# A change to a kernel

A Trainium2 kernel in raw Bass. Each change is traced through the code before it is run; then its result is given, and at the end why.

## The inputs

The reference program's inputs, by name, type and shape:

~~~text
x: float32 [16, 128, 256]
ctx_768: float32 [16, 128, 192]
mask_BxS_bk0: bool [16, 128]
g_xattn: float32 [1]
g_ffn: float32 [1]
L0_xattn_Wq: float32 [256, 256]
L0_xattn_Wkv: float32 [512, 192]
L0_ffn_w_router: float32 [256, 8]
L0_ffn_fc1_w: float32 [8, 256, 512]
L0_ffn_fc2_w: float32 [8, 256, 256]
L0_ffn_gate_w: float32 [256, 512]
L0_ffn_up_w: float32 [256, 512]
L0_ffn_down_w: float32 [512, 256]
~~~

## The kernel

This version passes the check below. Parts that the changes do not touch are left out, as marked.

~~~python
from contextlib import ExitStack
import numpy as np
import concourse.bass as bass
from concourse import mybir
ALU = mybir.AluOpType
ACT = mybir.ActivationFunctionType
F32 = mybir.dt.float32
F32R = mybir.dt.float32r
BF16 = mybir.dt.bfloat16
I32 = mybir.dt.int32
U32 = mybir.dt.uint32
U8 = mybir.dt.uint8
AX_X = mybir.AxisListType.X
P = 128
HEADS = 16
HD = 16
PIECES = 6
VW = 32
NV = 8
K_ROWS = [(0, 0), (0, 1), (0, 2), (1, 3), (1, 4), (2, 5)]
Q_ROWS = [(0, 0), (0, 3), (0, 5), (1, 1), (1, 4), (2, 2)]
TURN = 8
CLAMPED = "the tables are clamped to this range on the chip"
HEAD = 5
EPS = 1e-5
TWO_ONES = float(np.array([0x3F803F80], np.uint32).view(np.float32)[0])
class Tile:
    def __init__(self, i, c):
        self.i, self.c = i, c
    def n(self, plus=0):
        return self.c + plus if isinstance(self.i, int) else self.i * TURN + (self.c + plus)
# ... lines 32 to 34 left out
    def since(self, first):
        return not isinstance(self.i, int) or self.c >= first
def build_program(nc, x, ctx_t, mask, gates, wq, wk, wv, w_router, fc1, fc2, gate_w, up_w, down_w, out):
    T, D = x.shape
    B = T // P
    G = B // 2
    TG = 2 * P
    HK = P // 2
    E = w_router.shape[2]
    FI = fc1.shape[2] // 2
    ISH = gate_w.shape[2]
    R = T + P
    NULL_ROW = E * R
    NT = (2 * T + E * (P - 1)) // P
    NW = -(-NT // 8)
    ROW = D + 2
    CH = 4
    NCH = B // CH
    NJ = ISH // P
    xs = nc.dram_tensor("dispatched", (NULL_ROW + P, ROW), F32, kind="Internal").ap()
    ys = nc.dram_tensor("expert_rows", (2 * T, D), F32, kind="Internal").ap()
# ... lines 56 to 58 left out
    with ExitStack() as es:
        start = {}
        def sb(name, shape, dt=F32):
            start[name] = (nc.sbuf_base + 31) // 32 * 32
            return es.enter_context(nc.sbuf_tensor(name, shape, dt))
        def over(name, place, shape, words=0):
            return nc.alloc_sbuf_tensor_at(name, shape, F32R, offset=start[place] + 4 * words)
        def sem(name):
            return es.enter_context(nc.semaphore(name))
# ... lines 68 to 86 left out
        xn = work[:, 0:2 * D].rearrange("p (j d) -> p j d", j=2)
        xn_t = work[:, 2 * D:4 * D].rearrange("p (k t) -> p k t", k=2)
        q_rest, k_rest = work[:, 4 * D:6 * D], work[:, 6 * D:8 * D]
        q_pc = work[:, 8 * D:11 * D].bitcast(BF16).rearrange("p (s t) -> p s t", s=3)
        k_pc = work[:, 11 * D:14 * D].bitcast(BF16).rearrange("p (s t) -> p s t", s=3)
# ... lines 92 to 94 left out
        probs = sb("probs", [P, 4, 8, P])
        hid_0 = sb("hid_0", [P, NJ, CH * P])
        sig_0 = sb("sig_0", [P, 2, CH * P])
        ident = sb("ident", [P, P])
        ident_b = sb("ident_b", [P, P], BF16)
        before = sb("before", [P, P], BF16)
        ones_b = sb("ones_b", [P, P], BF16)
# ... lines 102 to 207 left out
        ps = es.enter_context(nc.psum_tensor("ps", [P, 8, 512], F32))
        ps_s = ps[:, 0:2, :].rearrange("p b (h t) -> p (b h) t", h=4)
        ps_t = ps[:, 2:4, :].rearrange("p b (h t) -> p (b h) t", h=4)
        ps_o = ps[:, 4, :]
        ps_kq = ps[:, 5, :]
        ps_q0 = ps[:, 2, :]
        ps_v = ps[:, 6, :]
        ps_c = ps[:, 7, :]
        ps_x = ps_c.rearrange("p (k t) -> p k t", k=2)
# ... lines 217 to 234 left out
        S = {n: sem(n) for n in names}
# ... lines 236 to 245 left out
        k_done, q_done, v_done, v_ok = S["k_done"], S["q_done"], S["v_done"], S["v_ok"]
        k_ok, q_ok = [S["k1_ok"], S["k2_ok"], S["k3_ok"]], [S["q1_ok"], S["q2_ok"], S["q3_ok"]]
        kr_ok, qr_ok, nm_ok = S["kr_ok"], S["qr_ok"], S["nm_ok"]
        g0_done, u0_done, sig_taken, hid0_ok = S["g0_done"], S["u0_done"], S["sig_read"], S["hid0_ok"]
        ctx_in, qst, kst, rows_in, scat = two("ctx_in"), two("qst"), two("kst"), two("rows_in"), two("scat")
        khi = two("khi")
        s_done, max_ok, st_done, probs_ok, pv_done = (four("s_done"), four("max_ok"), four("st_done"),
                                                      four("probs_ok"), four("pv_done"))
# ... lines 254 to 280 left out
        def live(g):
            return 0 <= g < G
        def expert_steps(eng, body, load=None):
            def run(i, c, n):
                values = load(i, c, n) if load else None
                for r in range(n):
                    body(Tile(i, c + r), *([values[r]] if load else []))
# ... lines 288 to 291 left out
            run(0, HEAD + TURN * turns, NT - HEAD - TURN * turns)
        block = es.enter_context(nc.Block())
        def copied(taken, g):
            return 96 + 48 * (g // 2) if taken is kst else 96 * (g // 2 + 1)
        @block.sync
        def _(sp):
            sp.dma_start(x_all[:, 0:2, :], x_view[:, 0:2, :]).then_inc(x_in0, 16)
            def load_ctx(g):
                if g >= 2:
                    sp.wait_ge(k_done, g - 1)
                    sp.wait_ge(v_done, g - 1)
                sp.dma_start(ctx_s[:, g % 2], ctx_t[:, :, TG * g:TG * g + TG]).then_inc(ctx_in[g % 2], 16)
            def stack_free(g):
                if g >= 2:
                    for j in range(2):
                        for h in range(2):
                            sp.wait_ge(st_done[j][h], g - 1)
            def stack_k(g, piece):
                sp.wait_ge(k_ok[piece], g + 1)
                for p, row in K_ROWS:
                    if p == piece and not (g >= 2 and p == 0):
                        sp.dma_start(k_st[row:PIECES * HD:PIECES, g % 2].rearrange("p h t -> p (h t)"),
                                     k_pc[:, p, :]).then_inc(kst[g % 2], 16)
            def stack_q(g, piece):
                sp.wait_ge(q_ok[piece], g + 1)
                for p, row in Q_ROWS:
                    if p == piece:
                        sp.dma_start(q_st[row:PIECES * HD:PIECES, g % 2].rearrange("p h t -> p (h t)"),
                                     q_pc[:, p, :]).then_inc(qst[g % 2], 16)
            def max_rows(g, j):
                sp.wait_ge(maxt_ok[j], g + 1)
                if g >= 2:
                    sp.wait_ge(st_done[j][0], g - 1)
                    sp.wait_ge(st_done[j][1], g - 1)
                sp.dma_start(q_st[PIECES * HD:PIECES * HD + 3, g % 2, :, P * j:P * j + P],
                             mx_t[:, j, :]).then_inc(rows_in[j], 16)
# ... lines 328 to 338 left out
            stack_k(0, 2)
            stack_q(0, 1)
            stack_q(0, 2)
            for s in range(2, G + 3):
                if live(s - 3):
                    max_rows(s - 3, 0)
                if live(s - 2) and s > 2:
                    stack_q(s - 2, 0)
                    stack_q(s - 2, 1)
                    stack_q(s - 2, 2)
# ... lines 349 to 396 left out
        def _(pool):
# ... lines 398 to 421 left out
            def power1(b0, b1, count):
                pool.wait_ge(ln1_var, count)
                nc.gpsimd.tensor_tensor(rs1[:, b0:b1], ve1[:, b0:b1], mhalf[:, b0:b1], ALU.pow).then_inc(rs1_ok, 1)
            def power2(g, j):
                pool.wait_ge(ln2_var[j], g + 1)
                nc.gpsimd.tensor_tensor(rs2[:, g % 2, j:j + 1], ve2[:, g % 2, j:j + 1], mhalf[:, 0:1],
                                        ALU.pow).then_inc(rs2_ok[j], 1)
            def dispatch(g):
                u = g // 2 if g < 6 else g - 3
                if g == units[u][0]:
                    pool.wait_ge(slots_ok, u + 1)
                    pool.wait_ge(w_ok, u + 1)
                    pool.wait_ge(dup_ok[0], units[u][-1] + 1)
                    pool.wait_ge(dup_ok[1], units[u][-1] + 1)
                for m in range(4):
                    if (g, m) == (G - 4, 1):
                        power2(G - 1, 0)
                    if (g, m) == (G - 3, 0):
                        power2(G - 1, 1)
                    nc.gpsimd.indirect_dma_start(
                        xs, bass.IndirectOffsetOnAxis(slot_u[:, g, m:m + 1], 0), rows_of[g][:, m, :], None,
                        bounds_check=NULL_ROW + P - 1, oob_is_err=False).then_inc(scat[u == 1] if g else scat_first, 16)
            def third(g, taken, rest, second, out, ready):
                pool.wait_ge(second, g + 1)
                if g:
                    pool.wait_ge(taken[(g - 1) % 2], copied(taken, g - 1))
                nc.gpsimd.tensor_tensor(out[:, 2, :], rest, out[:, 1, :], ALU.subtract).then_inc(ready, 1)
            def stack_k_high(g):
                pool.wait_ge(k_ok[0], g + 1)
                for j in range(2):
                    for h in range(2):
                        pool.wait_ge(st_done[j][h], g - 1)
                for p, row in K_ROWS:
                    if p == 0:
                        nc.gpsimd.dma_start(k_st[row:PIECES * HD:PIECES, g % 2].rearrange("p h t -> p (h t)"),
                                            k_pc[:, p, :]).then_inc(khi[g % 2], 16)
            power1(0, 2, 1)
            power1(2, 4, 2)
            pool.wait_ge(rs1_ok, 2)
            nc.gpsimd.memset(k_f[PIECES * HD:PIECES * HD + 3, :], TWO_ONES).then_inc(kones_ok, 1)
            pool.wait_ge(kones_ok, 1)
            third(0, kst, k_rest, k_ok[1], k_pc, k_ok[2])
            third(0, qst, q_rest, q_ok[1], q_pc, q_ok[2])
            power1(4, B, 3)
            third(1, kst, k_rest, k_ok[1], k_pc, k_ok[2])
            third(1, qst, q_rest, q_ok[1], q_pc, q_ok[2])
            for s in range(2, G + 2):
                if live(s - 3):
                    power2(s - 3, 0)
                if live(s - 6):
                    dispatch(s - 6)
                if live(s - 3):
                    power2(s - 3, 1)
                if live(s):
                    third(s, kst, k_rest, k_ok[1], k_pc, k_ok[2])
                    stack_k_high(s)
                    third(s, qst, q_rest, q_ok[1], q_pc, q_ok[2])
            dispatch(G - 4)
            dispatch(G - 3)
            dispatch(G - 2)
# ... lines 482 to 508 left out
        def _(sa):
            sa.dma_start(wk_s[:, :, :, :], wk).then_inc(wk_in, 16)
            sa.dma_start(wq_s[:, :, :, :], wq).then_inc(wq_in, 16)
            def load_experts(e):
                sa.dma_start(fc1_s[:, 2 * e:2 * e + 2, :], fc1[:, 2 * e:2 * e + 2, :]).then_inc(fc1_in, 16)
                sa.dma_start(fc2_s[:, 2 * e:2 * e + 2, :], fc2[:, 2 * e:2 * e + 2, :]).then_inc(fc2_in, 16)
            def norm1(g):
                sa.wait_ge(nm_ok, min(g + 1, 3))
                if g:
                    sa.wait_ge(xnt_done, g)
                for j in range(2):
                    b = 2 * g + j
                    nc.scalar.activation(xn[:, j, :], x_all[:, b, :], ACT.Identity, bias=nm1[:, b:b + 1],
                                         scale=rm1[:, b:b + 1]).then_inc(xn_ok, 1)
            def first(g, done, taken, out, ready, whole=ps_kq):
                sa.wait_ge(done, g + 1)
                if g:
                    sa.wait_ge(taken[(g - 1) % 2], copied(taken, g - 1))
                if taken is kst and g >= 3:
                    sa.wait_ge(khi[(g - 1) % 2], 48 * ((g - 1) // 2))
                nc.scalar.activation(out[:, 0, :], whole, ACT.Copy).then_inc(ready, 1)
            def second(g, rest_ok, rest, out, ready):
                sa.wait_ge(rest_ok, g + 1)
                nc.scalar.activation(out[:, 1, :], rest, ACT.Copy).then_inc(ready, 1)
            def normed_t(g):
                sa.wait_ge(xnt_done, g + 1)
                if g:
                    sa.wait_ge(q_done, g)
                nc.scalar.activation(xn_t[:, :, :], ps_v.rearrange("p (k t) -> p k t", k=2),
                                     ACT.Copy).then_inc(xnt_ok, 1)
            def values_in(g):
                sa.wait_ge(v_done, g + 1)
                if g == 0:
                    sa.wait_ge(v_ones_ok, 1)
                    sa.wait_ge(tanh_ok, 1)
                if g >= 2:
                    sa.wait_ge(pv_done[0][1], g - 1)
                    sa.wait_ge(pv_done[1][1], g - 1)
                dst = v_s[:, g % 2].rearrange("p j (h e) -> p j h e", e=VW)[:, :, :, 0:HD]
                nc.scalar.activation(dst, ps_v.rearrange("p (j h e) -> p j h e", j=2, h=HEADS), ACT.Copy,
                                     scale=tg[:, 0:1]).then_inc(v_ok, 1)
            def max_t(g, j):
                sa.wait_ge(maxt_done[j], g + 1)
                if g:
                    sa.wait_ge(rows_in[j], 16 * g)
                nc.scalar.activation(mx_t[:, j, :], ps_m, ACT.Copy).then_inc(maxt_ok[j], 1)
            def exp(g, j, h):
                sa.wait_ge(st_done[j][h], g + 1)
                if g:
                    sa.wait_ge(pv_done[j][h], g)
                nc.scalar.activation(probs[:, 2 * j + h], ps_t, ACT.Exp, scale=HD ** -0.5
                                     ).then_inc(probs_ok[j][h], 1)
            def heads_out(g, j):
                sa.wait_ge(pv_done[j][1], g + 1)
                if j:
                    sa.wait_ge(ot_done[0], g + 1)
                elif g:
                    sa.wait_ge(ot_done[1], g)
                nc.scalar.activation(ot_s[:, :], ps_o, ACT.Copy).then_inc(ot_ok[j], 1)
            def second_row(g, j):
                sa.wait_ge(xn2_ok[j], g + 1)
                nc.scalar.activation(rows_of[g][:, 2 * j + 1, 0:D], rows_of[g][:, 2 * j, 0:D],
                                     ACT.Copy).then_inc(dup_ok[j], 1)
            def tokens_t(g):
                sa.wait_ge(x2t_done, g + 1)
                nc.scalar.activation(xt_all[:, :, TG * g:TG * g + TG], ps_x, ACT.Copy).then_inc(xt_ok, 1)
            def second_score(g):
                if g not in ended:
                    return
                n = 2 * len(units[ended[g]])
                sa.wait_ge(dif_ok, ended[g] + 1)
                nc.scalar.activation(ex[:, 0:n, :], dif[:, 0:n, :], ACT.Exp).then_inc(ex_ok, 1)
# ... lines 581 to 593 left out
            norm1(0)
            normed_t(0)
            norm1(1)
            first(0, k_done, kst, k_pc, k_ok[0])
            second(0, kr_ok, k_rest, k_pc, k_ok[1])
            first(0, q_done, qst, q_pc, q_ok[0], ps_q0)
            second(0, qr_ok, q_rest, q_pc, q_ok[1])
            sa.wait_ge(q_ok[0], 1)
            for p, row in Q_ROWS:
                if p == 0:
                    sa.dma_start(q_st[row:PIECES * HD:PIECES, 0].rearrange("p h t -> p (h t)"),
                                 q_pc[:, p, :]).then_inc(qst[0], 16)
            values_in(0)
            normed_t(1)
            for s in range(2, G + 2):
                if live(s - 4):
                    exp(s - 4, 1, 1)
                if live(s - 5):
                    tokens_t(s - 5)
                if live(s - 2) and s > 2:
                    first(s - 2, q_done, qst, q_pc, q_ok[0])
                if live(s - 3):
                    max_t(s - 3, 0)
                if live(s - 2) and s > 2:
                    values_in(s - 2)
                    second(s - 2, qr_ok, q_rest, q_pc, q_ok[1])
                if live(s - 5):
                    second_row(s - 5, 0)
                if live(s - 4):
                    heads_out(s - 4, 1)
                if live(s - 1) and s > 2:
                    normed_t(s - 1)
                if live(s) and s > 2:
                    norm1(s)
                if live(s - 3):
                    exp(s - 3, 0, 0)
                    max_t(s - 3, 1)
                if live(s - 1):
                    first(s - 1, k_done, kst, k_pc, k_ok[0])
                if s == 2:
                    norm1(s)
                if live(s - 3):
                    exp(s - 3, 0, 1)
                if s == G + 1:
                    tanh_0(0)
                if live(s - 3):
                    heads_out(s - 3, 0)
                    exp(s - 3, 1, 0)
                if live(s - 1):
                    second(s - 1, kr_ok, k_rest, k_pc, k_ok[1])
                if live(s - 5):
                    second_score(s - 5)
                    second_row(s - 5, 1)
# ... lines 647 to 759 left out
        def _(ve):
            links = [0]
            def link(ins):
                links[0] += 1
                ins.then_inc(dve_link, 1)
                ve.wait_ge(dve_link, links[0])
# ... lines 766 to 770 left out
            nc.vector.memset(ones_r[:, :], 1.0).then_inc(const_ok, 1)
            nc.vector.memset(ones_b[:, :], 1.0).then_inc(const_ok, 1)
            nc.vector.memset(cum[:, :], 0.0).then_inc(cum_ok, 1)
            def stats(b0, b1):
                for b in range(b0, b1):
                    nc.vector.bn_stats(st1[:, b, :], x_all[:, b, :]).then_inc(dve_link, 1)
                links[0] += b1 - b0
                ve.wait_ge(dve_link, links[0])
                for b in range(b0, b1):
                    nc.vector.bn_aggr(mv1[:, b, :], st1[:, b, :]).then_inc(dve_link, 1)
                links[0] += b1 - b0
                ve.wait_ge(dve_link, links[0])
                nc.vector.tensor_scalar(ve1[:, b0:b1], mv1[:, b0:b1, 1], EPS, None, ALU.add).then_inc(ln1_var, 1)
            def first_norm(b0, b1, count):
                ve.wait_ge(rs1_ok, count)
                link(nc.vector.tensor_tensor(rm1[:, b0:b1], rs1[:, b0:b1], mask_f[:, b0:b1], ALU.mult))
                nc.vector.scalar_tensor_tensor(nm1[:, b0:b1], mv1[:, b0:b1, 0], -1.0, rm1[:, b0:b1],
                                               ALU.mult, ALU.mult).then_inc(nm_ok, 1)
# ... lines 789 to 792 left out
            def times_0(j):
                ve.wait_ge(sig_taken, j + 1)
                ve.wait_ge(u0_done, j + 1)
                nc.vector.scalar_tensor_tensor(hid_a[:, j, :], sig_a[:, :], 0.5, ps[:, BANKS_0[1], :],
                                               ALU.mult, ALU.mult).then_inc(hid0_ok, 1)
            def rest(g, whole, high, low, last, out, ready):
                ve.wait_ge(high, g + 1)
                if g:
                    ve.wait_ge(last, g)
                nc.vector.tensor_tensor(out, whole, low[:, 0, :], ALU.subtract).then_inc(ready, 1)
            def maxima(g, j, h):
                ve.wait_ge(s_done[j][h], g + 1)
                if g:
                    ve.wait_ge(pieces_ok[j], g)
                nc.vector.reduce_max(mx[:, j, 8 * h:8 * h + 8], ps_s, AX_X).then_inc(max_ok[j][h], 1)
            def pieces(g, j):
                ve.wait_ge(max_ok[j][0], g + 1)
                ve.wait_ge(max_ok[j][1], g + 1)
                if g:
                    ve.wait_ge(maxt_done[j], g)
                link(nc.vector.tensor_scalar(mx_pc[:, j, 0, :], mx[:, j, :], -1.0, None, ALU.mult))
                link(nc.vector.scalar_tensor_tensor(mx_rest[:, :], mx[:, j, :], -1.0, mx_pc[:, j, 0, :],
                                                    ALU.mult, ALU.subtract))
                link(nc.vector.tensor_copy(mx_pc[:, j, 1, :], mx_rest[:, :]))
                nc.vector.tensor_tensor(mx_pc[:, j, 2, :], mx_rest[:, :], mx_pc[:, j, 1, :],
                                        ALU.subtract).then_inc(pieces_ok[j], 1)
            atts = [att[:, :], att_1[:, :]]
            def attended(g, j):
                ve.wait_ge(ot_done[j], g + 1)
                o = ps_o.rearrange("p (h e) -> p h e", e=VW)
                link(nc.vector.reciprocal(rsum[:, :], o[:, :, HD]))
                nc.vector.tensor_tensor(atts[j].rearrange("p (h e) -> p h e", e=HD), o[:, :, 0:HD],
                                        rsum[:, :].unsqueeze(2).broadcast_to([P, HEADS, HD]),
                                        ALU.mult).then_inc(o_read[j], 1)
            def residual(g, j):
                ve.wait_ge(o_read[j], g + 1)
                xb = x_all[:, 2 * g + j, :]
                link(nc.vector.tensor_tensor(xb, xb, atts[j], ALU.add))
                link(nc.vector.bn_stats(st2[:, :], xb))
                link(nc.vector.bn_aggr(mv2[:, g % 2, j, :], st2[:, :]))
                nc.vector.tensor_scalar(ve2[:, g % 2, j:j + 1], mv2[:, g % 2, j, 1:2], EPS, None, ALU.add
                                        ).then_inc(ln2_var[j], 1)
            def norm2(g, j):
                ve.wait_ge(rs2_ok[j], g + 1)
                if g == G - 2:
                    ve.wait_ge(v_done, G)
                    ve.wait_ge(q_ok[2], G)
                elif g == 4:
                    ve.wait_ge(scat_first, 64)
                elif g == 5:
                    ve.wait_ge(scat[0], 64)
                nc.vector.tensor_scalar(rows_of[g][:, 2 * j, 0:D], x_all[:, 2 * g + j, :], mv2[:, g % 2, j, 0:1],
                                        rs2[:, g % 2, j:j + 1], ALU.subtract, ALU.mult).then_inc(xn2_ok[j], 1)
            def logits(g):
                at = g - units[g // 2 if g < 6 else g - 3][0]
                ve.wait_ge(router_done, g + 1)
                nc.vector.tensor_copy(lg[:, 2 * at:2 * at + 2, :],
                                      ps_c[:, 0:2 * NV].rearrange("p (j e) -> p j e", j=2)[:, :, 0:8]
                                      ).then_inc(lg_read, 1)
# ... lines 852 to 911 left out
            ones = v_s[:, :, :, :].rearrange("p a j (h e) -> p (a j h) e", e=VW)[:, :, HD:HD + 1]
            nc.vector.memset(ones, 1.0).then_inc(v_ones_ok, 1)
            ve.wait_ge(x_in0, 16)
            stats(0, 2)
            ve.wait_ge(small_in, 32)
            link(nc.vector.tensor_copy(mask_f[:, :], mask_u[:, :].bitcast(U8)))
            first_norm(0, 2, 1)
            ve.wait_ge(x_in1, 16)
            stats(2, 4)
            first_norm(2, 4, 2)
            rest(0, ps_kq, k_ok[0], k_pc, k_ok[2], k_rest, kr_ok)
            rest(0, ps_q0, q_ok[0], q_pc, q_ok[2], q_rest, qr_ok)
            ve.wait_ge(x_rest, 16)
            stats(4, B)
            rest(1, ps_kq, k_ok[0], k_pc, k_ok[2], k_rest, kr_ok)
            first_norm(4, B, 3)
            ve.wait_ge(const_ok, 11)
            nc.vector.tensor_copy(e_f[:, :], e_i[:, :]).then_inc(dve_link, 1)
            nc.vector.tensor_copy(t_f[:, :], t_i[:, :]).then_inc(dve_link, 1)
# ... lines 931 to 934 left out
            for s in range(2, G + 2):
                if live(s - 2):
                    maxima(s - 2, 0, 0)
                if live(s - 1) and s > 2:
                    rest(s - 1, ps_kq, k_ok[0], k_pc, k_ok[2], k_rest, kr_ok)
                if live(s - 4):
                    norm2(s - 4, 0)
                    norm2(s - 4, 1)
# ... lines 943 to 950 left out
                    attended(s - 3, 0)
                if live(s - 2):
                    pieces(s - 2, 0)
                if live(s - 3):
                    residual(s - 3, 0)
                if live(s - 2):
                    maxima(s - 2, 1, 0)
                if live(s - 1):
                    rest(s - 1, ps_kq, q_ok[0], q_pc, q_ok[2], q_rest, qr_ok)
                if live(s - 5):
                    weights(s - 5)
                if s == G + 1:
# ... lines 963 to 966 left out
                    logits(s - 4)
                if live(s - 2):
                    pieces(s - 2, 1)
                if s == G + 1:
                    times_0(1)
                if live(s - 4):
                    choice(s - 4)
# ... lines 974 to 1156 left out
        def _(pe):
            def keys_main(g):
                if g == 0:
                    pe.wait_ge(wk_in, 16)
                elif g == 1:
                    pe.wait_ge(kr_ok, 1)
                else:
                    pe.wait_ge(qr_ok, g)
                pe.wait_ge(ctx_in[g % 2], 16 * (g // 2 + 1))
                for c in range(2):
                    nc.tensor.matmul(ps_kq[:, TG * c:TG * c + TG], wk_s[:, 0, c, :], ctx_s[:, g % 2, 0, :],
                                     start=c == 0, stop=False)
            def keys_rest(g, c):
                last = nc.tensor.matmul(ps_kq[:, TG * c:TG * c + TG], wk_s[0:HK, 1, c, :], ctx_s[0:HK, g % 2, 1, :],
                                        start=False, stop=c == 1)
                if c:
                    last.then_inc(k_done, 1)
            def values_main(g):
                if g == 0:
                    pe.wait_ge(wv_in, 16)
                pe.wait_ge(xnt_ok, g + 1)
                for j in range(2):
                    nc.tensor.matmul(ps_v[:, D * j:D * j + D], ctx_s[:, g % 2, 0, P * j:P * j + P], wv_s[:, 0, :],
                                     start=j == 0, stop=False)
            def values_rest(g, j):
                last = nc.tensor.matmul(ps_v[:, D * j:D * j + D], ctx_s[HK:P, g % 2, 1, P * j:P * j + P],
                                        wv_s[HK:P, 1, :], start=False, stop=j == 1)
                if j:
                    last.then_inc(v_done, 1)
            def queries(g):
                pe.wait_ge(xnt_ok, g + 1)
                if g == 0:
                    pe.wait_ge(wq_in, 16)
                else:
                    pe.wait_ge(kr_ok, g + 1)
                whole = ps_kq if g else ps_q0
                for c in range(2):
                    for k in range(2):
                        last = nc.tensor.matmul(whole[:, TG * c:TG * c + TG], wq_s[:, k, c, :], xn_t[:, k, :],
                                                start=k == 0, stop=k == 1)
                last.then_inc(q_done, 1)
            def normed_t(g):
                if g:
                    pe.wait_ge(v_ok, g)
                pe.wait_ge(xn_ok, 2 * g + 2)
                for k in range(2):
                    for j in range(2):
                        at = TG * k + P * j
                        last = nc.tensor.matmul(ps_v[:, at:at + P], xn[:, j, P * k:P * k + P], ident[:, :],
                                                is_transpose=True, start=True, stop=True)
                last.then_inc(xnt_done, 1)
            def scores(g, j, h):
                if (j, h) == (0, 0):
                    pe.wait_ge(qst[g % 2], 96 * (g // 2 + 1))
                    pe.wait_ge(kst[g % 2], copied(kst, g))
                    if g >= 2:
                        pe.wait_ge(khi[g % 2], 48 * (g // 2))
                    if g:
                        pe.wait_ge(max_ok[1][1], g)
                elif h:
                    pe.wait_ge(max_ok[j][0], g + 1)
                else:
                    pe.wait_ge(max_ok[0][1], g + 1)
                for n in range(8):
                    at = (slice(0, PIECES * HD), g % 2, 8 * h + n, slice(P * j, P * j + P))
                    last = nc.tensor.matmul(ps_s[:, n, :], q_st[at], k_st[at], start=True, stop=True)
                last.then_inc(s_done[j][h], 1)
            def max_t(g, j):
                pe.wait_ge(pieces_ok[j], g + 1)
                if j:
                    pe.wait_ge(maxt_ok[0], g + 1)
                    if g >= 2:
                        pe.wait_ge(lg_read, g - 1)
                elif g == 0:
                    pe.wait_ge(tanh_ok, 1)
                else:
                    pe.wait_ge(maxt_ok[1], g)
                    if g >= 2:
                        pe.wait_ge(xt_ok, g - 1)
                nc.tensor.matmul(ps_m, mx_pc[:, j, :, :].rearrange("p c h -> p (c h)"), ident_b[:, :],
                                 is_transpose=True, start=True, stop=True).then_inc(maxt_done[j], 1)
            def scores_t(g, j, h):
                if h == 0:
                    pe.wait_ge(rows_in[j], 16 * (g + 1))
                    if j:
                        pe.wait_ge(probs_ok[0][1], g + 1)
                    elif g:
                        pe.wait_ge(probs_ok[1][1], g)
                    else:
                        pe.wait_ge(kones_ok, 1)
                else:
                    pe.wait_ge(probs_ok[j][0], g + 1)
                for n in range(8):
                    at = (slice(0, PIECES * HD + 3), g % 2, 8 * h + n, slice(P * j, P * j + P))
                    last = nc.tensor.matmul(ps_t[:, n, :], k_st[at], q_st[at], start=True, stop=True)
                last.then_inc(st_done[j][h], 1)
            def values(g, j, h):
                pe.wait_ge(probs_ok[j][h], g + 1)
                if h == 0:
                    if j:
                        pe.wait_ge(o_read[0], g + 1)
                    else:
                        pe.wait_ge(v_ok, g + 1)
                        if g:
                            pe.wait_ge(o_read[1], g)
                for n in range(8):
                    head = 8 * h + n
                    row, blk = VW * (head % 4), P * (head // 4)
                    last = nc.tensor.matmul(ps_o[row:row + VW, blk:blk + P],
                                            v_s[:, g % 2, j, VW * head:VW * head + VW], probs[:, 2 * j + h, n, :],
                                            start=True, stop=True)
                last.then_inc(pv_done[j][h], 1)
            def values_t(g, j):
                pe.wait_ge(ot_ok[j], g + 1)
                for blk in range(4):
                    last = nc.tensor.matmul(ps_o[:, P * blk:P * blk + P], ot_s[:, P * blk:P * blk + P], ident[:, :],
                                            is_transpose=True, start=True, stop=True)
                last.then_inc(ot_done[j], 1)
# ... lines 1275 to 1363 left out
            for c in range(2):
                keys_rest(0, c)
            queries(0)
            keys_main(1)
            values_main(0)
            for c in range(2):
                keys_rest(1, c)
                values_rest(0, c)
            normed_t(1)
            values_main(1)
            for j in range(2):
                values_rest(1, j)
            scores(0, 0, 0)
            scores(0, 0, 1)
            for s in range(2, G + 2):
                if live(s - 1):
                    queries(s - 1)
                if live(s - 2):
                    scores(s - 2, 1, 0)
# ... lines 1383 to 1577 left out
def kernel(x, ctx_768, mask_BxS_bk0, g_xattn, g_ffn, L0_xattn_Wq, L0_xattn_Wkv, L0_ffn_w_router,
# ... lines 1579 to 1611 left out
    args = [nc.dram_tensor(n, a.shape, mybir.dt.from_np(a.dtype), kind="ExternalInput").ap()
            for n, a in arrays.items()]
    out = nc.dram_tensor("out", (batch * seq, d), F32, kind="ExternalOutput").ap()
# ... lines 1615 to 1618 left out
~~~

## The check

Each version is built for the chip and then run in the instruction-level simulator with its race detector on. The run must end, and the outputs must be finite and agree with the reference within bounds. A version can fail by a data race, a semaphore race, a deadlock, NaN or inf, wrong values, a read of memory that it has not written, or a refusal by the build. The simulator fills memory that was never written with NaN and refuses most reads of bytes that still belong to an earlier tile.

## Change 1, to the kernel above

~~~diff
--- before.py
+++ after.py
@@ -95,6 +95,16 @@
         probs = sb("probs", [P, 4, 8, P])
         hid_0 = sb("hid_0", [P, NJ, CH * P])
         sig_0 = sb("sig_0", [P, 2, CH * P])
+        pc_1 = hid_0[:, :, :].rearrange("p j t -> p (j t)").bitcast(BF16)
+        q_pc1 = pc_1[:, 0:6 * D].rearrange("p (s t) -> p s t", s=3)
+        k_pc1 = pc_1[:, 6 * D:12 * D].rearrange("p (s t) -> p s t", s=3)
+        q_rest1, k_rest1 = sig_0[:, 0, :], sig_0[:, 1, :]
+        def q_homes(g):
+            return (q_pc1, q_rest1) if g == 1 else (q_pc, q_rest)
+        def k_homes(g):
+            return (k_pc1, k_rest1) if g == 1 else (k_pc, k_rest)
+        def home_before(g):
+            return g - 1 if g >= 3 else 0
         ident = sb("ident", [P, P])
         ident_b = sb("ident_b", [P, P], BF16)
         before = sb("before", [P, P], BF16)
@@ -210,7 +220,8 @@
         ps_t = ps[:, 2:4, :].rearrange("p b (h t) -> p (b h) t", h=4)
         ps_o = ps[:, 4, :]
         ps_kq = ps[:, 5, :]
-        ps_q0 = ps[:, 2, :]
+        ps_q = [ps[:, 2, :], ps[:, 3, :]]
+        ps_n1 = ps[:, 4, :]
         ps_v = ps[:, 6, :]
         ps_c = ps[:, 7, :]
         ps_x = ps_c.rearrange("p (k t) -> p k t", k=2)
@@ -292,7 +303,11 @@
             run(0, HEAD + TURN * turns, NT - HEAD - TURN * turns)
         block = es.enter_context(nc.Block())
         def copied(taken, g):
-            return 96 + 48 * (g // 2) if taken is kst else 96 * (g // 2 + 1)
+            if taken is qst:
+                return 96 * (g // 2 + 1)
+            return 80 + 48 * (g // 2) if g % 2 == 0 else 48 * (g // 2 + 1)
+        def high_copied(g):
+            return 16 + 48 * (g // 2) if g % 2 == 0 else 48 * (g // 2 + 1)
         @block.sync
         def _(sp):
             sp.dma_start(x_all[:, 0:2, :], x_view[:, 0:2, :]).then_inc(x_in0, 16)
@@ -309,15 +324,15 @@
             def stack_k(g, piece):
                 sp.wait_ge(k_ok[piece], g + 1)
                 for p, row in K_ROWS:
-                    if p == piece and not (g >= 2 and p == 0):
+                    if p == piece and not (p == 0 and (g or row == K_ROWS[2][1])):
                         sp.dma_start(k_st[row:PIECES * HD:PIECES, g % 2].rearrange("p h t -> p (h t)"),
-                                     k_pc[:, p, :]).then_inc(kst[g % 2], 16)
+                                     k_homes(g)[0][:, p, :]).then_inc(kst[g % 2], 16)
             def stack_q(g, piece):
                 sp.wait_ge(q_ok[piece], g + 1)
                 for p, row in Q_ROWS:
                     if p == piece:
                         sp.dma_start(q_st[row:PIECES * HD:PIECES, g % 2].rearrange("p h t -> p (h t)"),
-                                     q_pc[:, p, :]).then_inc(qst[g % 2], 16)
+                                     q_homes(g)[0][:, p, :]).then_inc(qst[g % 2], 16)
             def max_rows(g, j):
                 sp.wait_ge(maxt_ok[j], g + 1)
                 if g >= 2:
@@ -339,10 +354,16 @@
             stack_k(0, 2)
             stack_q(0, 1)
             stack_q(0, 2)
-            for s in range(2, G + 3):
+            stack_k(1, 1)
+            stack_k(1, 2)
+            load_ctx(2)
+            stack_q(1, 0)
+            stack_q(1, 1)
+            stack_q(1, 2)
+            for s in range(3, G + 3):
                 if live(s - 3):
                     max_rows(s - 3, 0)
-                if live(s - 2) and s > 2:
+                if live(s - 2) and s > 3:
                     stack_q(s - 2, 0)
                     stack_q(s - 2, 1)
                     stack_q(s - 2, 2)
@@ -441,30 +462,34 @@
                     nc.gpsimd.indirect_dma_start(
                         xs, bass.IndirectOffsetOnAxis(slot_u[:, g, m:m + 1], 0), rows_of[g][:, m, :], None,
                         bounds_check=NULL_ROW + P - 1, oob_is_err=False).then_inc(scat[u == 1] if g else scat_first, 16)
-            def third(g, taken, rest, second, out, ready):
+            def third(g, taken, second, homes, ready):
                 pool.wait_ge(second, g + 1)
-                if g:
-                    pool.wait_ge(taken[(g - 1) % 2], copied(taken, g - 1))
+                if g >= 2:
+                    pool.wait_ge(taken[home_before(g) % 2], copied(taken, home_before(g)))
+                out, rest = homes
                 nc.gpsimd.tensor_tensor(out[:, 2, :], rest, out[:, 1, :], ALU.subtract).then_inc(ready, 1)
             def stack_k_high(g):
                 pool.wait_ge(k_ok[0], g + 1)
-                for j in range(2):
-                    for h in range(2):
-                        pool.wait_ge(st_done[j][h], g - 1)
+                if g >= 2:
+                    for j in range(2):
+                        for h in range(2):
+                            pool.wait_ge(st_done[j][h], g - 1)
                 for p, row in K_ROWS:
-                    if p == 0:
+                    if p == 0 and (g or row == K_ROWS[2][1]):
                         nc.gpsimd.dma_start(k_st[row:PIECES * HD:PIECES, g % 2].rearrange("p h t -> p (h t)"),
-                                            k_pc[:, p, :]).then_inc(khi[g % 2], 16)
+                                            k_homes(g)[0][:, p, :]).then_inc(khi[g % 2], 16)
             power1(0, 2, 1)
             power1(2, 4, 2)
             pool.wait_ge(rs1_ok, 2)
             nc.gpsimd.memset(k_f[PIECES * HD:PIECES * HD + 3, :], TWO_ONES).then_inc(kones_ok, 1)
             pool.wait_ge(kones_ok, 1)
-            third(0, kst, k_rest, k_ok[1], k_pc, k_ok[2])
-            third(0, qst, q_rest, q_ok[1], q_pc, q_ok[2])
-            power1(4, B, 3)
-            third(1, kst, k_rest, k_ok[1], k_pc, k_ok[2])
-            third(1, qst, q_rest, q_ok[1], q_pc, q_ok[2])
+            stack_k_high(0)
+            third(0, kst, k_ok[1], k_homes(0), k_ok[2])
+            third(0, qst, q_ok[1], q_homes(0), q_ok[2])
+            power1(4, 6, 3)
+            third(1, kst, k_ok[1], k_homes(1), k_ok[2])
+            stack_k_high(1)
+            third(1, qst, q_ok[1], q_homes(1), q_ok[2])
             for s in range(2, G + 2):
                 if live(s - 3):
                     power2(s - 3, 0)
@@ -472,10 +497,15 @@
                     dispatch(s - 6)
                 if live(s - 3):
                     power2(s - 3, 1)
+                if s == 3:
+                    stack_k_high(2)
                 if live(s):
-                    third(s, kst, k_rest, k_ok[1], k_pc, k_ok[2])
-                    stack_k_high(s)
-                    third(s, qst, q_rest, q_ok[1], q_pc, q_ok[2])
+                    third(s, kst, k_ok[1], k_homes(s), k_ok[2])
+                    if s > 2:
+                        stack_k_high(s)
+                    else:
+                        power1(6, B, 4)
+                    third(s, qst, q_ok[1], q_homes(s), q_ok[2])
             dispatch(G - 4)
             dispatch(G - 3)
             dispatch(G - 2)
@@ -513,28 +543,29 @@
                 sa.dma_start(fc1_s[:, 2 * e:2 * e + 2, :], fc1[:, 2 * e:2 * e + 2, :]).then_inc(fc1_in, 16)
                 sa.dma_start(fc2_s[:, 2 * e:2 * e + 2, :], fc2[:, 2 * e:2 * e + 2, :]).then_inc(fc2_in, 16)
             def norm1(g):
-                sa.wait_ge(nm_ok, min(g + 1, 3))
+                sa.wait_ge(nm_ok, min(g + 1, 4))
                 if g:
                     sa.wait_ge(xnt_done, g)
                 for j in range(2):
                     b = 2 * g + j
                     nc.scalar.activation(xn[:, j, :], x_all[:, b, :], ACT.Identity, bias=nm1[:, b:b + 1],
                                          scale=rm1[:, b:b + 1]).then_inc(xn_ok, 1)
-            def first(g, done, taken, out, ready, whole=ps_kq):
+            def first(g, done, taken, homes, ready, whole=ps_kq):
                 sa.wait_ge(done, g + 1)
-                if g:
-                    sa.wait_ge(taken[(g - 1) % 2], copied(taken, g - 1))
-                if taken is kst and g >= 3:
-                    sa.wait_ge(khi[(g - 1) % 2], 48 * ((g - 1) // 2))
-                nc.scalar.activation(out[:, 0, :], whole, ACT.Copy).then_inc(ready, 1)
-            def second(g, rest_ok, rest, out, ready):
+                if g >= 2:
+                    last = home_before(g)
+                    sa.wait_ge(taken[last % 2], copied(taken, last))
+                    if taken is kst:
+                        sa.wait_ge(khi[last % 2], high_copied(last))
+                nc.scalar.activation(homes[0][:, 0, :], whole, ACT.Copy).then_inc(ready, 1)
+            def second(g, rest_ok, homes, ready):
                 sa.wait_ge(rest_ok, g + 1)
-                nc.scalar.activation(out[:, 1, :], rest, ACT.Copy).then_inc(ready, 1)
+                nc.scalar.activation(homes[0][:, 1, :], homes[1], ACT.Copy).then_inc(ready, 1)
             def normed_t(g):
                 sa.wait_ge(xnt_done, g + 1)
                 if g:
                     sa.wait_ge(q_done, g)
-                nc.scalar.activation(xn_t[:, :, :], ps_v.rearrange("p (k t) -> p k t", k=2),
+                nc.scalar.activation(xn_t[:, :, :], (ps_n1 if g == 1 else ps_v).rearrange("p (k t) -> p k t", k=2),
                                      ACT.Copy).then_inc(xnt_ok, 1)
             def values_in(g):
                 sa.wait_ge(v_done, g + 1)
@@ -594,44 +625,56 @@
             norm1(0)
             normed_t(0)
             norm1(1)
-            first(0, k_done, kst, k_pc, k_ok[0])
-            second(0, kr_ok, k_rest, k_pc, k_ok[1])
-            first(0, q_done, qst, q_pc, q_ok[0], ps_q0)
-            second(0, qr_ok, q_rest, q_pc, q_ok[1])
+            first(0, k_done, kst, k_homes(0), k_ok[0])
+            second(0, kr_ok, k_homes(0), k_ok[1])
+            first(0, q_done, qst, q_homes(0), q_ok[0], ps_q[0])
+            normed_t(1)
+            second(0, qr_ok, q_homes(0), q_ok[1])
             sa.wait_ge(q_ok[0], 1)
             for p, row in Q_ROWS:
                 if p == 0:
                     sa.dma_start(q_st[row:PIECES * HD:PIECES, 0].rearrange("p h t -> p (h t)"),
                                  q_pc[:, p, :]).then_inc(qst[0], 16)
+            first(1, k_done, kst, k_homes(1), k_ok[0])
             values_in(0)
-            normed_t(1)
-            for s in range(2, G + 2):
+            first(1, q_done, qst, q_homes(1), q_ok[0], ps_q[1])
+            second(1, kr_ok, k_homes(1), k_ok[1])
+            norm1(2)
+            second(1, qr_ok, q_homes(1), q_ok[1])
+            values_in(1)
+            normed_t(2)
+            load_experts(0)
+            first(2, k_done, kst, k_homes(2), k_ok[0])
+            for s in range(3, G + 2):
                 if live(s - 4):
                     exp(s - 4, 1, 1)
                 if live(s - 5):
                     tokens_t(s - 5)
-                if live(s - 2) and s > 2:
-                    first(s - 2, q_done, qst, q_pc, q_ok[0])
+                if live(s - 2) and s > 4:
+                    first(s - 2, q_done, qst, q_homes(s - 2), q_ok[0])
                 if live(s - 3):
                     max_t(s - 3, 0)
-                if live(s - 2) and s > 2:
+                if live(s - 2) and s > 4:
                     values_in(s - 2)
-                    second(s - 2, qr_ok, q_rest, q_pc, q_ok[1])
+                    second(s - 2, qr_ok, q_homes(s - 2), q_ok[1])
                 if live(s - 5):
                     second_row(s - 5, 0)
                 if live(s - 4):
                     heads_out(s - 4, 1)
-                if live(s - 1) and s > 2:
-                    normed_t(s - 1)
-                if live(s) and s > 2:
+                if live(s - 1):
+                    if s == 3:
+                        values_in(2)
+                        first(2, q_done, qst, q_homes(2), q_ok[0])
+                        second(2, kr_ok, k_homes(2), k_ok[1])
+                    else:
+                        normed_t(s - 1)
+                if live(s):
                     norm1(s)
                 if live(s - 3):
                     exp(s - 3, 0, 0)
                     max_t(s - 3, 1)
-                if live(s - 1):
-                    first(s - 1, k_done, kst, k_pc, k_ok[0])
-                if s == 2:
-                    norm1(s)
+                if live(s - 1) and s > 3:
+                    first(s - 1, k_done, kst, k_homes(s - 1), k_ok[0])
                 if live(s - 3):
                     exp(s - 3, 0, 1)
                 if s == G + 1:
@@ -639,8 +682,10 @@
                 if live(s - 3):
                     heads_out(s - 3, 0)
                     exp(s - 3, 1, 0)
-                if live(s - 1):
-                    second(s - 1, kr_ok, k_rest, k_pc, k_ok[1])
+                if s == 3:
+                    second(2, qr_ok, q_homes(2), q_ok[1])
+                if live(s - 1) and s > 3:
+                    second(s - 1, kr_ok, k_homes(s - 1), k_ok[1])
                 if live(s - 5):
                     second_score(s - 5)
                     second_row(s - 5, 1)
@@ -771,10 +816,11 @@
             nc.vector.memset(ones_r[:, :], 1.0).then_inc(const_ok, 1)
             nc.vector.memset(ones_b[:, :], 1.0).then_inc(const_ok, 1)
             nc.vector.memset(cum[:, :], 0.0).then_inc(cum_ok, 1)
-            def stats(b0, b1):
+            def sums_of(b0, b1):
                 for b in range(b0, b1):
                     nc.vector.bn_stats(st1[:, b, :], x_all[:, b, :]).then_inc(dve_link, 1)
                 links[0] += b1 - b0
+            def moments(b0, b1):
                 ve.wait_ge(dve_link, links[0])
                 for b in range(b0, b1):
                     nc.vector.bn_aggr(mv1[:, b, :], st1[:, b, :]).then_inc(dve_link, 1)
@@ -795,11 +841,11 @@
                 ve.wait_ge(u0_done, j + 1)
                 nc.vector.scalar_tensor_tensor(hid_a[:, j, :], sig_a[:, :], 0.5, ps[:, BANKS_0[1], :],
                                                ALU.mult, ALU.mult).then_inc(hid0_ok, 1)
-            def rest(g, whole, high, low, last, out, ready):
+            def rest(g, whole, high, homes, last, ready):
                 ve.wait_ge(high, g + 1)
-                if g:
-                    ve.wait_ge(last, g)
-                nc.vector.tensor_tensor(out, whole, low[:, 0, :], ALU.subtract).then_inc(ready, 1)
+                if g >= 2:
+                    ve.wait_ge(last, home_before(g) + 1)
+                nc.vector.tensor_tensor(homes[1], whole, homes[0][:, 0, :], ALU.subtract).then_inc(ready, 1)
             def maxima(g, j, h):
                 ve.wait_ge(s_done[j][h], g + 1)
                 if g:
@@ -912,19 +958,23 @@
             ones = v_s[:, :, :, :].rearrange("p a j (h e) -> p (a j h) e", e=VW)[:, :, HD:HD + 1]
             nc.vector.memset(ones, 1.0).then_inc(v_ones_ok, 1)
             ve.wait_ge(x_in0, 16)
-            stats(0, 2)
+            sums_of(0, 2)
+            moments(0, 2)
             ve.wait_ge(small_in, 32)
             link(nc.vector.tensor_copy(mask_f[:, :], mask_u[:, :].bitcast(U8)))
             first_norm(0, 2, 1)
             ve.wait_ge(x_in1, 16)
-            stats(2, 4)
+            sums_of(2, 4)
+            moments(2, 4)
             first_norm(2, 4, 2)
-            rest(0, ps_kq, k_ok[0], k_pc, k_ok[2], k_rest, kr_ok)
-            rest(0, ps_q0, q_ok[0], q_pc, q_ok[2], q_rest, qr_ok)
+            rest(0, ps_kq, k_ok[0], k_homes(0), k_ok[2], kr_ok)
+            rest(0, ps_q[0], q_ok[0], q_homes(0), q_ok[2], qr_ok)
             ve.wait_ge(x_rest, 16)
-            stats(4, B)
-            rest(1, ps_kq, k_ok[0], k_pc, k_ok[2], k_rest, kr_ok)
-            first_norm(4, B, 3)
+            sums_of(4, 6)
+            moments(4, 6)
+            rest(1, ps_kq, k_ok[0], k_homes(1), k_ok[2], kr_ok)
+            first_norm(4, 6, 3)
+            rest(1, ps_q[1], q_ok[0], q_homes(1), q_ok[2], qr_ok)
             ve.wait_ge(const_ok, 11)
             nc.vector.tensor_copy(e_f[:, :], e_i[:, :]).then_inc(dve_link, 1)
             nc.vector.tensor_copy(t_f[:, :], t_i[:, :]).then_inc(dve_link, 1)
@@ -935,8 +985,10 @@
             for s in range(2, G + 2):
                 if live(s - 2):
                     maxima(s - 2, 0, 0)
-                if live(s - 1) and s > 2:
-                    rest(s - 1, ps_kq, k_ok[0], k_pc, k_ok[2], k_rest, kr_ok)
+                if s == 2:
+                    sums_of(6, 7)
+                if live(s - 1) and s > 3:
+                    rest(s - 1, ps_kq, k_ok[0], k_homes(s - 1), k_ok[2], kr_ok)
                 if live(s - 4):
                     norm2(s - 4, 0)
                     norm2(s - 4, 1)
@@ -951,12 +1003,16 @@
                     attended(s - 3, 0)
                 if live(s - 2):
                     pieces(s - 2, 0)
+                if s == 2:
+                    rest(2, ps_kq, k_ok[0], k_homes(2), k_ok[2], kr_ok)
                 if live(s - 3):
                     residual(s - 3, 0)
                 if live(s - 2):
                     maxima(s - 2, 1, 0)
-                if live(s - 1):
-                    rest(s - 1, ps_kq, q_ok[0], q_pc, q_ok[2], q_rest, qr_ok)
+                if s == 2:
+                    sums_of(7, 9)
+                if live(s - 1) and s > 3:
+                    rest(s - 1, ps_kq, q_ok[0], q_homes(s - 1), q_ok[2], qr_ok)
                 if live(s - 5):
                     weights(s - 5)
                 if s == G + 1:
@@ -967,6 +1023,11 @@
                     logits(s - 4)
                 if live(s - 2):
                     pieces(s - 2, 1)
+                if s == 2:
+                    sums_of(9, B)
+                    moments(6, B)
+                    rest(2, ps_kq, q_ok[0], q_homes(2), q_ok[2], qr_ok)
+                    first_norm(6, B, 4)
                 if s == G + 1:
                     times_0(1)
                 if live(s - 4):
@@ -1160,6 +1221,8 @@
                     pe.wait_ge(wk_in, 16)
                 elif g == 1:
                     pe.wait_ge(kr_ok, 1)
+                elif g == 2:
+                    pe.wait_ge(kr_ok, 2)
                 else:
                     pe.wait_ge(qr_ok, g)
                 pe.wait_ge(ctx_in[g % 2], 16 * (g // 2 + 1))
@@ -1174,6 +1237,8 @@
             def values_main(g):
                 if g == 0:
                     pe.wait_ge(wv_in, 16)
+                if g == 1:
+                    pe.wait_ge(v_ok, 1)
                 pe.wait_ge(xnt_ok, g + 1)
                 for j in range(2):
                     nc.tensor.matmul(ps_v[:, D * j:D * j + D], ctx_s[:, g % 2, 0, P * j:P * j + P], wv_s[:, 0, :],
@@ -1187,30 +1252,30 @@
                 pe.wait_ge(xnt_ok, g + 1)
                 if g == 0:
                     pe.wait_ge(wq_in, 16)
-                else:
+                elif g >= 2:
                     pe.wait_ge(kr_ok, g + 1)
-                whole = ps_kq if g else ps_q0
+                whole = ps_kq if g >= 2 else ps_q[g]
                 for c in range(2):
                     for k in range(2):
                         last = nc.tensor.matmul(whole[:, TG * c:TG * c + TG], wq_s[:, k, c, :], xn_t[:, k, :],
                                                 start=k == 0, stop=k == 1)
                 last.then_inc(q_done, 1)
             def normed_t(g):
-                if g:
+                if g >= 2:
                     pe.wait_ge(v_ok, g)
                 pe.wait_ge(xn_ok, 2 * g + 2)
+                to = ps_n1 if g == 1 else ps_v
                 for k in range(2):
                     for j in range(2):
                         at = TG * k + P * j
-                        last = nc.tensor.matmul(ps_v[:, at:at + P], xn[:, j, P * k:P * k + P], ident[:, :],
+                        last = nc.tensor.matmul(to[:, at:at + P], xn[:, j, P * k:P * k + P], ident[:, :],
                                                 is_transpose=True, start=True, stop=True)
                 last.then_inc(xnt_done, 1)
             def scores(g, j, h):
                 if (j, h) == (0, 0):
                     pe.wait_ge(qst[g % 2], 96 * (g // 2 + 1))
                     pe.wait_ge(kst[g % 2], copied(kst, g))
-                    if g >= 2:
-                        pe.wait_ge(khi[g % 2], 48 * (g // 2))
+                    pe.wait_ge(khi[g % 2], high_copied(g))
                     if g:
                         pe.wait_ge(max_ok[1][1], g)
                 elif h:
@@ -1244,6 +1309,7 @@
                         pe.wait_ge(probs_ok[1][1], g)
                     else:
                         pe.wait_ge(kones_ok, 1)
+                        pe.wait_ge(qr_ok, 2)
                 else:
                     pe.wait_ge(probs_ok[j][0], g + 1)
                 for n in range(8):
@@ -1364,19 +1430,41 @@
             for c in range(2):
                 keys_rest(0, c)
             queries(0)
+            normed_t(1)
             keys_main(1)
             values_main(0)
             for c in range(2):
                 keys_rest(1, c)
                 values_rest(0, c)
-            normed_t(1)
+            queries(1)
             values_main(1)
             for j in range(2):
                 values_rest(1, j)
+            normed_t(2)
             scores(0, 0, 0)
+            keys_main(2)
+            for c in range(2):
+                keys_rest(2, c)
             scores(0, 0, 1)
-            for s in range(2, G + 2):
-                if live(s - 1):
+            values_main(2)
+            for j in range(2):
+                values_rest(2, j)
+            scores(0, 1, 0)
+            max_t(0, 0)
+            queries(2)
+            scores(0, 1, 1)
+            scores_t(0, 0, 0)
+            max_t(0, 1)
+            scores_t(0, 0, 1)
+            scores(1, 0, 0)
+            values(0, 0, 0)
+            values(0, 0, 1)
+            scores_t(0, 1, 0)
+            scores(1, 0, 1)
+            values_t(0, 0)
+            scores_t(0, 1, 1)
+            for s in range(3, G + 2):
+                if live(s - 1) and s > 3:
                     queries(s - 1)
                 if live(s - 2):
                     scores(s - 2, 1, 0)
~~~

### Trace

1. Inventory in diff order.
 - New homes for group 1: `q_pc1`, `k_pc1` in `hid_0`; `q_rest1`, `k_rest1` in `sig_0`; `home_before`.
 - PSUM: `ps_q` is banks 2 and 3, `ps_n1` is bank 4.
 - `copied` and `high_copied`: counts for kst, khi and qst.
 - SP: k copies split again, `load_ctx(2)` and the stacks of group 1 pulled out, loop from 3.
 - Pool: `third` takes homes, `stack_k_high` for groups 0 and 1, `power1` in four parts.
 - ACT: `norm1` to 4, `first`/`second` with homes, `normed_t(1)` from bank 4, prologue through `first(2, k)`, and at s = 3 `values_in(2)`, `first(2, q)`, `second(2, k)`.
 - DVE: `stats` split, `rest` for groups 1 and 2 moved.
 - PE: new waits, group 0's first products unrolled, loop from 3.

2. Homes. With D = 256 (two 128-row halves of `xn`, as its transposes show), `pc_1[:, 0:12 * D]` is 3072 bf16, or 1536 words of `hid_0`, whose row is NJ*512 words, so NJ of 3 or more is needed. `sig_0[:, 0, :]` has 512 words, like `k_rest`. The bf16 and f32 operands have the same forms as before. Who writes them first? `first(1)` writes piece 0, `rest(1)` the remainder, `second(1)` piece 1 and `third(1)` piece 2, each behind its count. The later writes of `hid_0` are partly left out, so their ordering is not visible here.

3. Counts, kst and khi. Group 0: SP sends piece 0 rows 0 and 1, piece 1 twice, piece 2 once: five copies, 80. `copied(kst, 0)` = 80. Pool sends row 2: khi[0] = 16. Group 1: three on SP give kst[1] = 48, three on Pool give khi[1] = 48; both functions say 48. Group 2: kst[0] = 128, khi[0] = 64; 80+48 and 16+48 agree. Group 3: 96 and 96. qst: 96 each group. The numbers hold.

4. Does dropping the wait for g = 1 in `first`, `rest`, `third` lose an order? Group 1 has its own bytes. Group 2 returns to group 0's: `first(2, k)` waits kst[0] >= 80 and khi[0] >= 16; `rest(2)` waits `k_ok[2]` >= 1, which means `third(0)` finished with k_rest; `third(2)` waits kst[0] >= 80. Group 3 follows group 2 by g-1. The reuse is ordered.

5. PSUM. `keys_main(1)` waits kr_ok 1, `keys_main(2)` kr_ok 2, so bank 5 has been read. `queries(1)` writes bank 3, and `scores_t(0, 0, 0)` writes banks 2 and 3 after `pe.wait_ge(qr_ok, 2)`; `rest(1, q)` itself waited for `q_ok[0]` 2, so both readers are done. Bank 4: `queries(1)` waits xnt_ok 2, which is ACT's read of `ps_n1`, before `values(0, 0, 0)` writes there. Bank 6: `values_main(1)` waits v_ok 1, `normed_t(2)` v_ok 2, `values_main(2)` xnt_ok 3. Each overwrite has its wait.

6. Norm counts. `moments(0,2)`, `(2,4)`, `(4,6)`, `(6,B)` raise ln1_var to 1..4; `power1` waits 1..4; `first_norm` waits 1..4. `norm1(2)` needs nm_ok 3, and tiles 4 and 5 are covered; `norm1(3)` needs 4. `links` counts the split sums before `moments` waits. Pool's `power1(6, B, 4)` stands after `third(2, k)`, which needs `k_ok[1]` 3, so it depends on ACT reaching `second(2, k)` at s = 3.

7. Can ACT reach that? Its prologue: `first(1, k)` needs k_done 2, `values_in(0)` v_done 1, `first(1, q)` q_done 2, `second(1)` kr_ok 2, `norm1(2)` nm_ok 3 and xnt_done 2, `values_in(1)` v_done 2, `normed_t(2)` xnt_done 3. PE issues `normed_t(2)` after v_ok 2 and xn_ok 6, both supplied. `first(2, k)` needs k_done 3: PE passes `scores(0, 0, 0)` and runs `keys_rest(2)`. `load_experts(0)` only issues DMAs. The prologue finishes.

8. ACT at s = 3, by hand. `exp(-1, 1, 1)` and `tokens_t(-2)` are not live. `first(1)` is skipped by s > 4. `max_t(0, 0)` needs maxt_done[0] 1: DVE `pieces(0, 0)` at s = 2 comes before its `rest(2, k)`, and PE gets there after `scores(0, 1, 0)`. `second_row` and `heads_out(-1, 1)` are not live. Next is `values_in(2)`. Its body past the first line is untouched by the diff:
 `if g >= 2: sa.wait_ge(pv_done[0][1], g - 1)` and `sa.wait_ge(pv_done[1][1], g - 1)`.
 With g = 2 both counts must be 1.

9. Who raises `pv_done[0][1]` to 1? PE's `values(0, 0, 1)`, behind `pe.wait_ge(probs_ok[j][h], g + 1)`, i.e. probs_ok[0][1] >= 1; before it `values(0, 0, 0)` needs probs_ok[0][0] >= 1. Those come only from ACT's `exp(0, 0, 0)` and `exp(0, 0, 1)`. Could one be issued earlier on ACT? The calls are `exp(s - 4, 1, 1)` and `exp(s - 3, ...)`; group 0's first is at s = 3, below the `if live(s - 1)` block with `values_in(2)`. The prologue calls none. ACT is in order, and its wait is ahead of exp on the same stream. PE therefore stops at `values(0, 0, 0)`, ACT at `values_in(2)`.

10. Was the old order free of this? There `values_in(2)` ran at s = 4, after all four exps of group 0 (the last at the top of s = 4). The two-slot `v_s[:, g % 2]` makes the wait real: group 2 overwrites group 0's values. The move by a turn put it ahead of the exps. PE's unrolled part would also need ACT's `first(2, q)`, which is behind the same wait, so DVE's `rest(2, q)` and Pool's `third(2, k)` stop too.

11. Does anything fail sooner? Steps 2 to 6 show no unordered access in the prologue and no operand outside the earlier forms. Unseen SP loop lines cannot release the ACT wait. The cycle ACT `values_in(2)` → PE `values(0, 0, 1)` → ACT `exp(0, 0, 1)` holds on every schedule. The forecast is a deadlock in the first pass of the loop.

Verdict before the run: it deadlocks (chance of passing: 3 in 100).

### Result

The version deadlocked.

~~~text
DeadlockException: Deadlock detected!
simulate(): machine quiescent with 21 timeline(s) still parked — deadlock:
  Core 0: ACT waits for PE, PE waits for ACT.
  The program has branches, so an instruction said to be still to come may never run.
  Core 0: ACT is stuck at I-1079 (EventSemaphore, just before kernel.py:579): pv_done01 (Sem169) is 0 and must be >= 1. PE I-3242 (Matmult, kernel.py:1331) would add 1, but comes 34 instructions after I-3204, where PE is stuck; 7 more instructions would add to it.
  Core 0: PE is stuck at I-3204 (Matmult, kernel.py:1317): probs_ok00 (Sem164) is 0 and m
~~~

## Trying a fix

Steps 8 to 10 found this: ACT's wait at kernel.py:579, `pv_done01` 0 against 1, is `values_in(2)` at s = 3, and PE's `probs_ok00` wait is `values(0, 0, 0)`. Both `pv_done` counts need group 0's exps, so `values_in(2)` belongs in turn 4; the cut message adds nothing.

~~~diff
--- before.py
+++ after.py
@@ -655,6 +655,7 @@
                 if live(s - 3):
                     max_t(s - 3, 0)
+                if live(s - 2) and s > 3:
+                    values_in(s - 2)
                 if live(s - 2) and s > 4:
-                    values_in(s - 2)
                     second(s - 2, qr_ok, q_homes(s - 2), q_ok[1])
                 if live(s - 5):
@@ -664,5 +665,4 @@
                 if live(s - 1):
                     if s == 3:
-                        values_in(2)
                         first(2, q_done, qst, q_homes(2), q_ok[0])
                         second(2, kr_ok, k_homes(2), k_ok[1])
~~~

At s = 4 `values_in(2)` follows `exp(0, 1, 1)`, its place before the change, so both `pv_done` counts can arrive; PE's `normed_t(3)` still waits for `v_ok` 3. `first(2, q)` and `second(2, k)` stay early and feed `qr_ok` 3 and `nm_ok` 4. The risk is Pool's `stack_k_high(2)`, now behind `power2(0, 1)`: `scores(2, 0, 0)` needs khi[0] at 64, and left-out PE lines decide that order. A pass is more likely. Chance of passing: 80 in 100.

The patched version passed the check.

The run confirms that `values_in(2)` in turn 4 gets both counts and that the feared order around `stack_k_high(2)` does not block; that fear was a guess at left-out PE lines. The patched version was not run on a chip. It cures the fault and gives up only this early call. The try's "PE's `probs_ok00` wait is `values(0, 0, 0)`" is false: `scores_t(0, 0, 1)` has that wait.

## Why change 1 failed

ACT is strict FIFO and TensorE's MATMULs run in program order, as the Trainium skill's page on the tensor engine states, so neither engine can pass its unmet wait. Before the change, `values_in(2)` came at s = 4, after all four exps of group 0. The wait must stay, because group 2 reuses group 0's slot of `v_s[:, g % 2]`. A chip would hang too (not run).

The trace in hindsight. The cause was found. Steps 8 and 9 decided it: the untouched waits in `values_in` at g = 2, and the group 0 exps placed below the call.

Step 9 is false in "PE therefore stops at `values(0, 0, 0)`". PE stops earlier, at `scores_t(0, 0, 1)`, on `probs_ok[0][0]` >= 1. After its first product, 31 more matmuls follow up to and including the last of `values(0, 0, 1)`, which fits the message's 34 instructions once waits are added.

Step 10 holds, though indirectly, in saying that PE's unrolled part needs ACT's `first(2, q)`. `scores(1, 0, 1)` waits for `max_ok[0][0]` 2, which DVE's `maxima(1, 0, 0)` raises after `rest(2, q)`.

The message confirms step 7's claim that ACT's prologue finishes. Step 3's SP counts for group 0 rest partly on left-out calls.

To carry over. When a call is moved earlier on an in-order engine, evaluate its inner waits at the new group number and check that the producer's own chain needs nothing issued after the call on that engine.
